# A change to a kernel

A Trainium2 kernel in raw Bass. Each change is traced through the code before it is run; then its result is given, and at the end why.

## The inputs

From the reference program:

~~~python
kernel_name = 'mk_cond_seq_d1_seqx_r4_e2ad25'
~~~

The reference program's inputs, by name, type and shape:

~~~text
x: float32 [2, 1024, 256]
itok_B_34_63: int32 [2]
fside_Bx16xSxS_0: float32 [2, 16, 1024, 1024]
mask_Bx1xSxS_bk0: bool [2, 1, 1024, 1024]
L0_cond_W_ada: float32 [256, 512]
L0_cond_b_ada: float32 [512]
L0_cond_Wq: float32 [256, 256]
L0_cond_bq: float32 [256]
L0_cond_Wk: float32 [256, 256]
L0_cond_bk: float32 [256]
L0_cond_Wv: float32 [256, 256]
L0_cond_bv: float32 [256]
L0_cond_Wo: float32 [256, 256]
L0_cond_bo: float32 [256]
L0_cond_W1: float32 [256, 1024]
L0_cond_b1: float32 [1024]
L0_cond_W2: float32 [1024, 256]
L0_cond_b2: float32 [256]
L0_cond_g2: float32 [256]
L0_cond_beta2: float32 [256]
~~~

## The kernel

This version passes the check below. Parts that the changes do not touch are left out, as marked.

~~~python
import math
from contextlib import ExitStack
import numpy as np
import concourse.bass as bass
from concourse import mybir
P = 128
B, S, D, H, F = 2, 1024, 256, 16, 1024
HD = D // H
U = B * H
T = S // P
DC = D // P
FC = F // P
GT = 4
GN = GT * P
NG = S // GN
MASKS_BESIDE = -(-B * S // P // (B * NG - 1))
QK = 2 * DC
LEAD = 2
VW = 32
QUADS = 4
QW = S // QUADS
STORED = (2, 3)
STAGED = 4
EPS = 1e-5
MASKED = -3.0e38
NO_KEY = 1.5e38
PE_MASKED = (6,)
POOL_MASKED = [t for t in range(T) if t not in PE_MASKED]
ACT_TILES = (2, 5)
MAGIC = 1.5 * 2.0**23
TWO_PI_1 = 6.28125
TWO_PI_2 = round((2 * math.pi - TWO_PI_1) * 2**20) / 2**20
TWO_PI_3 = 2 * math.pi - TWO_PI_1 - TWO_PI_2
PI_BELOW = 3.1415925
F32 = mybir.dt.float32
F32R = mybir.dt.float32r
BF16 = mybir.dt.bfloat16
U8 = mybir.dt.uint8
I32 = mybir.dt.int32
ALU = mybir.AluOpType
ACT = mybir.ActivationFunctionType
def layer_kernel(nc, a, out):
    q_parts = nc.dram_tensor("q_parts", (U, 2, HD, S), F32, kind="Internal").ap()
    k_parts = nc.dram_tensor("k_parts", (U, 3, HD, S), F32, kind="Internal").ap()
    x1_dram = nc.dram_tensor("x1_dram", (B, S, D), F32, kind="Internal").ap()
    ctx = ExitStack()
    with ctx:
        def sb(name, shape, dt=F32):
            return ctx.enter_context(nc.sbuf_tensor(name, shape, dt))
        def sem(name):
            return ctx.enter_context(nc.semaphore(name))
        def wait_apart(engine, *waits):
            targets = [(semaphore, engine.to_reg(value)) for semaphore, value in waits]
            engine.wait_ge(consts_in, 16 * len(const_loads))
            for semaphore, register in targets:
                engine.wait_ge(semaphore, register)
        def as_row(name, n):
            return a[name].rearrange("(o n) -> o n", o=1).broadcast_to([P, n])
        def as_columns(name):
            return a[name].rearrange("(c p) -> p c", p=P)
        def as_chunks(name):
            return a[name].rearrange("(c p) n -> p c n", p=P)
        early = ctx.enter_context(ExitStack())
        def early_sb(name, shape, dt=F32):
            return early.enter_context(nc.sbuf_tensor(name, shape, dt))
        ident, ident_bf = sb("ident", [P, P]), sb("ident_bf", [P, P], BF16)
        v_all = sb("v_all", [P, U, T, HD])
        ctx_all = sb("ctx_all", [P, B, T, D])
        q_st = sb("q_st", [P, 2, S], F32R)
        k_st = sb("k_st", [P, 2, S], F32R)
        v_st = sb("v_st", [P, 2, T, VW])
        raw_ctx = sb("raw_ctx", [P, QW])
        neg_max = sb("neg_max", [P, 2, T])
        inv_sum = sb("inv_sum", [P, QW // P, QUADS])
        cols = sb("cols", [P, 2 * FC + 2 * DC])
        t_i, t_bf = sb("t_i", [P, B], I32), sb("t_bf", [P, B], BF16)
        w_o = early_sb("w_o", [P, DC, D])
        w_1 = early_sb("w_1", [P, DC, F])
        w_2 = early_sb("w_2", [P, FC, D])
        neg_mask = early_sb("neg_mask", [P, B, T, S], BF16)
        ring = early_sb("ring", [P, T, S])
        big = early_sb("big", [P, 2, T, S])
        banks = ctx.enter_context(nc.psum_tensor("banks", [P, 8, 512], F32))
        big_words = big[:, :, :, :].rearrange("p a t s -> p (a t s)")
        taken = [0]
        def carve(*shape, dt=F32):
            n = int(np.prod(shape)) // (4 if dt == U8 else 1)
            flat = big_words[:, taken[0]:taken[0] + n]
            taken[0] += n
            assert taken[0] <= 2 * T * S
            if dt != F32:
                flat = flat.bitcast(dt)
            if len(shape) == 1:
                return flat
            names = "abc"[:len(shape)]
            sizes = dict(zip(names[1:], shape[1:]))
            return flat.rearrange(f"p ({' '.join(names)}) -> p {' '.join(names)}", **sizes)
        def over(row, n):
            return row.rearrange("p (o k) -> p o k", o=1).broadcast_to([P, n, row.shape[-1]])
        x1 = ctx_all
        mask_u8 = [carve(T, S, dt=U8) for _ in range(B)]
        w_q, w_k, w_v = (carve(DC, D) for _ in range(3))
        w_ada = carve(DC, 2 * D)
        mod = carve(B, 2 * D)
        silu_wide = carve(DC * B, P)
        assert taken[0] == T * S
        qk_parts = [carve(2, GN, dt=F32R) for _ in range(QK)]
        xT = [carve(DC, GN) for _ in range(NG)]
        qk_f32 = [carve(GN) for _ in range(2)]
        b_v = carve(D)
        b_ada = carve(2 * D)
        small = carve(32)
        freqs, b_q, b_k, b_qs = small[:, 0:1], small[:, 1:3], small[:, 3:5], small[:, 5:7]
        t_f, t_q, t_hi, t_lo = small[:, 8:10], small[:, 10:12], small[:, 12:14], small[:, 14:16]
        angle, turns, silu, e_neg = small[:, 16:20], small[:, 20:24], small[:, 24:28], small[:, 28:32]
        stats = carve(B, T, 6)
        mean_var = carve(B, T, 2)
        rstd = carve(B, T)
        consts_in, w_in, ffn_w_in = sem("consts_in"), sem("w_in"), sem("ffn_w_in")
        x_in_ready = [sem(f"x_in_ready{b}") for b in range(B)]
        x1_saved = sem("x1_saved")
        early_in, w_ada_in = sem("early_in"), sem("w_ada_in")
        mask_in, mask_done = [sem(f"mask_in{b}") for b in range(B)], sem("mask_done")
        angle_ready, sin_ready, en_ready = sem("angle_ready"), sem("sin_ready"), sem("en_ready")
        silu_ready, ada_ready = sem("silu_ready"), sem("ada_ready")
        var_ready, std_ready, x1_ready = sem("var_ready"), sem("std_ready"), sem("x1_ready")
        xT_ready, xT_saved = sem("xT_ready"), sem("xT_saved")
        qk_ready, qk_copied, qk_split = sem("qk_ready"), sem("qk_copied"), sem("qk_split")
        parts_saved = [sem(f"parts_saved{i}") for i in range(QK)]
        v_ready, v_saved, b_qs_ready = sem("v_ready"), sem("v_saved"), sem("b_qs_ready")
        dve_step, pool_step, fixed_ready = sem("dve_step"), sem("pool_step"), sem("fixed_ready")
        bias_in = [sem(f"bias_in{t}") for t in range(T)]
        shifted = sem("shifted")
        stacks_in = [sem(f"stacks_in{i}") for i in range(2)]
        def load_bias(sp, u, t):
            sp.dma_start(ring[:, t, :], a["bias"][u, t * P:(t + 1) * P, :]).then_inc(bias_in[t], 16)
        def load_stacks(sp, u, parity):
            for r in range(2):
                rows = slice(2 * HD * r, 2 * HD * (r + 1))
                for src, dst in ((q_parts[u, :, :, :], q_st), (k_parts[u, r:r + 2, :, :], k_st)):
                    sp.dma_start(dst[rows, parity, :].bitcast(F32), src.rearrange("a d s -> (a d) s"))\
                      .then_inc(stacks_in[parity], 16)
        def stored_parts(n, groups):
            return 16 * STORED[n // DC] * (1 + groups)
        early_loads = [(t_i[:, :], as_row("itok", B)), (freqs, a["freqs"].rearrange("(p o) -> p o", o=1))]
        const_loads = [
# ... lines 147 to 156 left out
        def project_v(pe, k):
            for i in range(2):
                pe.wait_ge(v_saved, 2 * k + i + 1)
                for j in range(2):
                    t = 2 * i + j
                    for kc in range(DC):
                        last = nc.tensor.matmul(banks[:, 4 + i, j * D:(j + 1) * D],
                                                xT[k % 2][:, kc, t * P:(t + 1) * P], w_v[:, kc, :],
                                                start=(kc == 0), stop=(kc == DC - 1))
                last.then_inc(v_ready, 1)
        def save_v(dve, k):
            b, g = divmod(k, NG)
            for i in range(2):
                dve.wait_ge(v_ready, 2 * k + i + 1)
                kt = g * GT + 2 * i
                nc.vector.tensor_tensor(
                    v_all[:, b * H:(b + 1) * H, kt:kt + 2, :].rearrange("p h t d -> p t h d"),
                    banks[:, 4 + i, :].rearrange("p (t h d) -> p t h d", t=2, h=H),
                    over(b_v, 2).rearrange("p t (h d) -> p t h d", h=H),
                    ALU.add).then_inc(v_saved, 1)
        block = ctx.enter_context(nc.Block())
        @block.sync
        def _(sp):
# ... lines 180 to 182 left out
            for b in range(B):
                sp.dma_start(x1[:, b, :, :], a["x"][b, :, :].rearrange("(t p) d -> p t d", p=P))\
                  .then_inc(x_in_ready[b], 16)
                for dst, src in (const_loads if b == 0 else []):
                    sp.dma_start(dst, src, allow_slow_non_contiguous=True).then_inc(consts_in, 16)
            for b in range(B):
                sp.dma_start(mask_u8[b], a["mask"][b, :, :].rearrange("(t p) k -> p t k", p=P))\
                  .then_inc(mask_in[b], 16)
            def store_x1(k):
                b, g = divmod(k, NG)
                sp.wait_ge(x1_ready, k + 1)
                sp.dma_start(x1_dram[b, g * GN:(g + 1) * GN, :].rearrange("(c p) d -> p c d", p=P),
                             x1[:, b, g * GT:(g + 1) * GT, :]).then_inc(x1_saved, 16)
# ... lines 196 to 215 left out
        def _(pool):
            for w, name in ((w_q, "Wq"), (w_k, "Wk"), (w_v, "Wv")):
                pool.dma_start(w, as_chunks(name)).then_inc(w_in, 16)
            pool.memset(q_st[:, :, :].bitcast(F32), 0.0)
            pool.memset(k_st[:, :, :].bitcast(F32), 0.0)
            pool.memset(v_st[:, :, :, :], 0.0).then_inc(pool_step, 1)
            pool.wait_ge(pool_step, 1)
            pool.memset(v_st[:, :, :, HD:HD + 1], 1.0)
            pool.wait_ge(consts_in, 16 * len(const_loads))
            pool.tensor_copy(ident_bf[:, :], ident[:, :]).then_inc(fixed_ready, 1)
            for dst, src in ffn_loads:
                pool.dma_start(dst, src, allow_slow_non_contiguous=True).then_inc(ffn_w_in, 16)
        @block.scalar
        def _(act):
# ... lines 230 to 233 left out
            def deviation(b):
                act.wait_ge(var_ready, b + 1)
                act.activation(rstd[:, b, :], mean_var[:, b, :, 1], ACT.Sqrt).then_inc(std_ready, 1)
# ... lines 237 to 239 left out
            def copy_xT(k):
                act.wait_ge(xT_ready, k + 1)
                for c in range(DC):
                    act.activation(xT[k % 2][:, c, :], banks[:, c, :], ACT.Copy).then_inc(xT_saved, 1)
            def convert_mask(first, end):
                for i in range(first, min(end, T * B)):
                    if i % T == 0:
                        act.wait_ge(mask_in[i // T], 16)
                    act.activation(neg_mask[:, i // T, i % T, :], mask_u8[i // T][:, i % T, :], ACT.Copy,
                                   scale=MASKED).then_inc(mask_done, 1)
            copy_xT(0)
            act.wait_ge(b_qs_ready, 1)
            for k in range(B * NG):
                b, g = divmod(k, NG)
                for n in range(QK):
# ... lines 255 to 259 left out
                    convert_mask(MASKS_BESIDE * k + n, MASKS_BESIDE * k + n + 1)
                if g == 0 and b + 1 < B:
                    deviation(b + 1)
                if k + 1 < B * NG:
# ... lines 264 to 268 left out
        def _(dve):
            steps = [0]
            def step(instruction):
                instruction.then_inc(dve_step, 1)
                steps[0] += 1
                dve.wait_ge(dve_step, steps[0])
            dve.sem_inc(qk_split, 2)
            dve.sem_inc(v_saved, 2)
            dve.sem_inc(shifted, LEAD)
            for n in range(QK):
                dve.sem_inc(parts_saved[n], stored_parts(n, 0))
            dve.wait_ge(early_in, 16 * len(early_loads))
            step(nc.vector.tensor_copy(t_f, t_i[:, :]))
# ... lines 282 to 294 left out
            for part in (TWO_PI_1, TWO_PI_2, TWO_PI_3):
                step(nc.vector.scalar_tensor_tensor(angle, turns, -part, angle, ALU.mult, ALU.add))
            step(nc.vector.tensor_scalar(angle[:, B:], angle[:, B:], math.pi / 2, None, ALU.add))
            nc.vector.tensor_scalar(angle, angle, PI_BELOW, -PI_BELOW, ALU.min, ALU.max)\
              .then_inc(angle_ready, 1)
            def moments(b):
                dve.wait_ge(x_in_ready[b], 16)
                for t in range(T):
                    last = nc.vector.bn_stats(stats[:, b, t, :], x1[:, b, t, :])
                return last
            def variance(b):
                step(moments(b))
                for t in range(T):
                    last = nc.vector.bn_aggr(mean_var[:, b, t, :], stats[:, b, t, :])
                step(last)
                nc.vector.tensor_scalar(mean_var[:, b, :, 1], mean_var[:, b, :, 1], EPS, None, ALU.add)\
                  .then_inc(var_ready, 1)
            dve.wait_ge(en_ready, 1)
            step(nc.vector.tensor_scalar(e_neg, e_neg, 1.0, None, ALU.add))
            step(nc.vector.reciprocal(e_neg, e_neg))
            step(nc.vector.tensor_tensor(silu, silu, e_neg, ALU.mult))
            nc.vector.tensor_copy(silu_wide, silu.rearrange("p (c o) -> p c o", o=1)
                                  .broadcast_to([P, DC * B, P])).then_inc(silu_ready, 1)
            dve.wait_ge(consts_in, 16 * len(const_loads))
            nc.vector.tensor_scalar(b_qs, b_q, HD ** -0.5, None, ALU.mult).then_inc(b_qs_ready, 1)
            variance(0)
            def modulate(k):
                b, g = divmod(k, NG)
                tiles = range(g * GT, (g + 1) * GT)
                if g == 0:
                    dve.wait_ge(std_ready, b + 1)
                    step(nc.vector.reciprocal(rstd[:, b, :], rstd[:, b, :]))
                    dve.wait_ge(ada_ready, b + 1)
                    step(nc.vector.tensor_tensor(mod[:, b, :], banks[:, 6 + b, :], b_ada, ALU.add))
                    step(nc.vector.tensor_scalar(mod[:, b, 0:D], mod[:, b, 0:D], 1.0, None, ALU.add))
                for t in tiles:
                    last = nc.vector.scalar_tensor_tensor(
                        x1[:, b, t, :], x1[:, b, t, :], mean_var[:, b, t, 0:1], mod[:, b, 0:D],
                        ALU.subtract, ALU.mult)
                step(last)
                for t in tiles:
                    last = nc.vector.scalar_tensor_tensor(
                        x1[:, b, t, :], x1[:, b, t, :], rstd[:, b, t:t + 1], mod[:, b, D:2 * D],
                        ALU.mult, ALU.add)
                last.then_inc(x1_ready, 1)
            modulate(0)
            for k in range(B * NG):
                b, g = divmod(k, NG)
                if g == 0 and b + 1 < B:
                    variance(b + 1)
                if k + 1 < B * NG:
                    modulate(k + 1)
                for n in range(QK):
                    dve.wait_ge(qk_copied, 2 + QK * k + n + 1)
                    dve.wait_ge(parts_saved[n], stored_parts(n, k))
                    hi, lo = (qk_parts[n][:, i, :] for i in range(2))
                    step(nc.vector.tensor_copy(hi, qk_f32[n % 2]))
                    nc.vector.tensor_tensor(lo, qk_f32[n % 2], hi.bitcast(F32), ALU.subtract)\
                      .then_inc(qk_split, 1)
                if k + 1 < B * NG:
                    save_v(dve, k)
        @block.tensor
        def _(pe):
            pe.sem_inc(xT_saved, DC)
            pe.sem_inc(qk_copied, 2)
            pe.wait_ge(silu_ready, 1)
            pe.wait_ge(w_ada_in, 16)
            for i in range(B):
                for c in range(DC):
                    last = nc.tensor.matmul(banks[:, 6 + i, :], silu_wide[:, c * B + i, :], w_ada[:, c, :],
                                            start=(c == 0), stop=(c == DC - 1))
                last.then_inc(ada_ready, 1)
            pe.wait_ge(consts_in, 16 * len(const_loads))
            def transpose_x1(k):
                b, g = divmod(k, NG)
                pe.wait_ge(x1_ready, k + 1)
                pe.wait_ge(xT_saved, DC * k + DC)
                for c in range(DC):
                    for i in range(GT):
                        last = nc.tensor.transpose(banks[:, c, i * P:(i + 1) * P],
                                                   x1[:, b, g * GT + i, c * P:(c + 1) * P], ident[:, :])
                last.then_inc(xT_ready, 1)
            transpose_x1(0)
            pe.wait_ge(w_in, 16 * 3)
            for k in range(B * NG):
                for n in range(QK):
                    w, c = (w_q, w_k)[n // DC], n % DC
                    pe.wait_ge(qk_copied, QK * k + n + 1)
                    for kc in range(DC):
                        if n == 0:
                            pe.wait_ge(xT_saved, DC + DC * k + kc + 1)
                        last = nc.tensor.matmul(banks[:, 2 + n % 2, :], w[:, kc, c * P:(c + 1) * P],
                                                xT[k % 2][:, kc, :], start=(kc == 0), stop=(kc == DC - 1))
                    last.then_inc(qk_ready, 1)
                if k + 1 < B * NG:
                    transpose_x1(k + 1)
                    project_v(pe, k)
        masked = sem("masked")
        scores_ready = sem("scores_ready")
        probs_ready = sem("probs_ready")
        pt_ready = [sem(f"pt_ready{i}") for i in range(2)]
        pt_saved = [sem(f"pt_saved{i}") for i in range(2)]
        v_staged = sem("v_staged")
        pv_done = sem("pv_done")
        raw_saved = sem("raw_saved")
        back_ready = sem("back_ready")
        inv_ready, ctx_stored = sem("inv_ready"), sem("ctx_stored")
        pts = [big[:, i, :, :] for i in range(2)]
        HALF = T // 2
        ctxT_ready = sem("ctxT_ready")
        out_back = banks[:, 7, 0:QW].rearrange("p (i j w) -> p i j w", i=QW // P, j=QUADS)
        def save_raw(act, u):
            act.wait_ge(pv_done, u + 3)
            act.wait_ge(back_ready, u + 1)
            act.activation(raw_ctx[:, :], banks[:, 6, 0:QW], ACT.Copy).then_inc(raw_saved, 1)
        def back(pe, u):
            pe.wait_ge(raw_saved, u + 2)
            pe.wait_ge(ctx_stored, u + 1)
            for i in range(QW // P):
                last = nc.tensor.transpose(banks[:, 7, i * P:(i + 1) * P],
                                           raw_ctx[:, i * P:(i + 1) * P], ident[:, :])
            last.then_inc(back_ready, 1)
        def invert_sums(dve, u):
            dve.wait_ge(back_ready, u + 2)
            nc.vector.reciprocal(inv_sum[:, :, :], out_back[:, :, :, HD]).then_inc(inv_ready, 1)
        def normalise(dve, u):
            dve.wait_ge(inv_ready, u + 1)
            dst = ctx_all[:, bass.ds(u // H, 1), :, bass.ds((u % H) * HD, HD)]\
                .rearrange("p o (j i) d -> p (o i) j d", i=QW // P)
            nc.vector.tensor_tensor(
                dst, out_back[:, :, :, 0:HD],
                inv_sum[:, :, :].rearrange("p i (j o) -> p i j o", o=1)
                .broadcast_to([P, QW // P, QUADS, HD]),
                ALU.mult).then_inc(ctx_stored, 1)
        def transpose_ctx(pe, k):
            b, g = divmod(k, NG)
            for c in range(DC):
                for i in range(GT):
                    last = nc.tensor.transpose(banks[:, DC * g + c, i * P:(i + 1) * P],
                                               ctx_all[:, b, g * GT + i, c * P:(c + 1) * P], ident[:, :])
            last.then_inc(ctxT_ready, 1)
        def head_pairs(engine, first, end, emit):
            assert first % 2 == 0 and end % 2 == 0
            with engine.Fori(0, (end - first) // 2) as i:
                for parity in range(2):
                    emit(2 * i + first + parity, parity)
        @block.sync
        def _(sp):
            def head(u, parity, ahead=True):
                for t in range(T):
                    sp.wait_ge(pt_ready[1], T + T * u - T + t + 1)
                    load_bias(sp, u, t)
                    if t == 5 and ahead:
                        sp.wait_ge(scores_ready, T * u)
                        load_stacks(sp, u + 1, 1 - parity)
            for n in range(QK):
                sp.wait_ge(parts_saved[n], stored_parts(n, NG * B))
            head(1, 1)
            head_pairs(sp, 2, U - 2, head)
            head(U - 2, 0)
            head(U - 1, 1, ahead=False)
        @block.gpsimd
        def _(pool):
            def head(u, parity):
                for t in POOL_MASKED:
                    pool.wait_ge(bias_in[t], 16 * u + 16)
                    pool.tensor_tensor(
                        ring[:, t, :], ring[:, t, :],
                        neg_mask[:, bass.ds(u // H, 1), t, :].rearrange("p o k -> p (o k)"),
                        ALU.add).then_inc(masked, 1)
            pool.wait_ge(mask_done, T)
            head_pairs(pool, 0, H, head)
            pool.wait_ge(mask_done, T * B)
            head_pairs(pool, H, U, head)
        @block.vector
        def _(dve):
            def shift(u, parity, t):
                s = 2 * (t % 2)
                if t in PE_MASKED:
                    in_ring = (bias_in[t], 16 * u + 16)
                else:
                    in_ring = (masked, len(POOL_MASKED) * u + POOL_MASKED.index(t) + 1)
                wait_apart(dve, (scores_ready, T * u + t + 1), in_ring)
                nc.vector.tensor_tensor_reduce(
                    out=ring[:, t, :], in0=banks[:, s:s + 2, :].rearrange("p b n -> p (b n)"),
                    in1=ring[:, t, :], scale=-1.0, scalar=NO_KEY, op0=ALU.add, op1=ALU.min,
                    accum_out=neg_max[:, parity, t:t + 1]).then_inc(shifted, 1)
            def head(u, parity, normalises=True, ahead=True):
                for t in range(T):
                    if t == 0:
                        dve.wait_ge(pv_done, u + 1)
                    if t + LEAD < T:
                        shift(u, parity, t + LEAD)
                    elif ahead:
                        shift(u + 1, 1 - parity, t + LEAD - T)
                    if t not in ACT_TILES:
                        dve.wait_ge(pt_ready[1], T + T * u + t + 1)
                        nc.vector.tensor_copy(pts[parity][:, HALF:T, t * P:(t + 1) * P],
                                              banks[:, 5, :].rearrange("p (k q) -> p k q", k=HALF))\
                          .then_inc(pt_saved[1], 1)
                    if t == 4 and normalises:
                        invert_sums(dve, u - 2)
                    if t == 5 and normalises:
                        normalise(dve, u - 2)
            dve.wait_ge(x1_saved, 16 * NG * B)
            dve.sem_inc(ctx_stored, 1)
            for t in range(LEAD):
                shift(0, 0, t)
            save_v(dve, B * NG - 1)
            head(0, 0, normalises=False)
            head(1, 1, normalises=False)
            head_pairs(dve, 2, U - 2, head)
            head(U - 2, 0)
            head(U - 1, 1, ahead=False)
            invert_sums(dve, U - 2)
            normalise(dve, U - 2)
        @block.scalar
        def _(act):
            def exponentials(u, parity, t):
                act.wait_ge(shifted, LEAD + T * u + t + 1)
                act.activation(ring[:, t, :], ring[:, t, :], ACT.Exp, scale=-1.0,
                               bias=neg_max[:, parity, t:t + 1]).then_inc(probs_ready, 1)
            def head(u, parity, saves=True, ahead=True):
                for t in range(T):
                    if t + 1 < T:
                        exponentials(u, parity, t + 1)
                    elif ahead:
                        exponentials(u + 1, 1 - parity, 0)
                    if t == 0:
                        act.wait_ge(pv_done, u + 1)
                        if saves:
                            save_raw(act, u - 2)
                    if t == 4:
                        act.activation(
                            v_st[:, parity, :, 0:HD],
                            v_all[:, bass.ds(u, 1), :, :].rearrange("p o t d -> p (o t) d"),
                            ACT.Copy).then_inc(v_staged, 1)
                    for half in range(2 if t in ACT_TILES else 1):
                        act.wait_ge(pt_ready[half], T * half + T * u + t + 1)
                        act.activation(pts[parity][:, half * HALF:(half + 1) * HALF, t * P:(t + 1) * P],
                                       banks[:, 4 + half, :].rearrange("p (k q) -> p k q", k=HALF),
                                       ACT.Copy).then_inc(pt_saved[half], 1)
            act.sem_inc(raw_saved, 1)
            for i in range(2):
                act.sem_inc(pt_saved[i], 1)
            exponentials(0, 0, 0)
            head(0, 0, saves=False)
            head(1, 1, saves=False)
            head_pairs(act, 2, U - 2, head)
            head(U - 2, 0)
            head(U - 1, 1, ahead=False)
            save_raw(act, U - 2)
        @block.tensor
        def _(pe):
            def scores(u, parity, t, b):
                s = 2 * (t % 2)
                if t == 0:
                    pe.wait_ge(stacks_in[parity], 64 * (u // 2) + 64)
                pe.wait_ge(shifted, T * u + t + 1)
                if t in PE_MASKED:
                    for c in range(S // 512):
                        nc.tensor.matmul(banks[:, s + c, :], ident_bf[:, :],
                                         neg_mask[:, b, t, c * 512:(c + 1) * 512], start=True, stop=False)
                for c in range(S // 512):
                    last = nc.tensor.matmul(banks[:, s + c, :], q_st[:, parity, t * P:(t + 1) * P],
                                            k_st[:, parity, c * 512:(c + 1) * 512],
                                            start=t not in PE_MASKED, stop=True)
                last.then_inc(scores_ready, 1)
            def transposes(u, t):
                pe.wait_ge(probs_ready, T * u + t + 1)
                for half in range(2):
                    pe.wait_ge(pt_saved[half], T * u + t + 1)
                    for k in range(HALF):
                        kt = half * HALF + k
                        last = nc.tensor.transpose(banks[:, 4 + half, k * P:(k + 1) * P],
                                                   ring[:, t, kt * P:(kt + 1) * P], ident[:, :])
                    last.then_inc(pt_ready[half], 1)
            def values(u, parity, kt):
                if kt == 0:
                    for half in range(2):
                        pe.wait_ge(pt_saved[half], T * u + T + 1)
                    pe.wait_ge(v_staged, u + 1)
                    pe.wait_ge(raw_saved, u + 1)
                for j in range(QUADS):
                    last = nc.tensor.matmul(banks[VW * j:VW * (j + 1), 6, 0:QW], v_st[:, parity, kt, :],
                                            pts[parity][:, kt, j * QW:(j + 1) * QW],
                                            start=(kt == 0), stop=(kt == T - 1))
                if kt == T - 1:
                    last.then_inc(pv_done, 1)
            def head(u, parity, b, ahead=True, before=2):
                for t in range(T):
                    if t + LEAD < T:
                        scores(u, parity, t + LEAD, b)
                    elif ahead:
                        scores(u + 1, 1 - parity, t + LEAD - T, b)
                    transposes(u, t)
                    if t == 1 and before >= 2:
                        back(pe, u - 2)
                    if before >= 1 and t % 2:
                        values(u - 1, 1 - parity, t - 1)
                        values(u - 1, 1 - parity, t)
            pe.sem_inc(pt_ready[1], T)
            pe.sem_inc(pv_done, 2)
            pe.sem_inc(back_ready, 1)
            pe.wait_ge(xT_saved, DC + DC * NG * B)
            scores(0, 0, 0, 0)
            pe.wait_ge(qk_copied, 2 + QK * NG * B)
            scores(0, 0, 1, 0)
            project_v(pe, B * NG - 1)
            pe.wait_ge(v_saved, 2 + 2 * NG * B)
            pe.wait_ge(fixed_ready, 1)
            pe.wait_ge(mask_done, T)
            head(0, 0, 0, before=0)
            for n in range(QK):
                pe.wait_ge(parts_saved[n], stored_parts(n, NG * B))
            head(1, 1, 0, before=1)
            head_pairs(pe, 2, H, lambda u, parity: head(u, parity, 0))
            pe.wait_ge(mask_done, T * B)
            head_pairs(pe, H, U - 2, lambda u, parity: head(u, parity, 1))
            head(U - 2, 0, 1)
            head(U - 1, 1, 1, ahead=False)
            back(pe, U - 2)
            pe.wait_ge(shifted, LEAD + T * U)
            pe.wait_ge(ctx_stored, 1 + H)
            for k in range(NG):
                transpose_ctx(pe, k)
            for kt in range(T):
                values(U - 1, 1, kt)
        early.close()
        gated_1 = [sb(f"gated_1_{part}", [P, FC, GN], F32R) for part in ("hi", "lo")]
        w_1_hi, w_2_hi = sb("w_1_hi", [P, DC, F], F32R), sb("w_2_hi", [P, FC, D], F32R)
        w_o_hi, w_o_lo = sb("w_o_hi", [P, DC, D], F32R), sb("w_o_lo", [P, DC, D], F32R)
        w_1_lo, w_2_lo = sb("w_1_lo", [P, DC, F], F32R), sb("w_2_lo", [P, FC, D], F32R)
        sig = sb("sig", [P, 2, GN])
        unsplit = sb("unsplit", [P, STAGED, GN])
        spare = sb("spare", [P, GN])
        hT_hi, hT_lo = (sb(f"hT_{part}", [P, B, NG * DC, GN], F32R) for part in ("hi", "lo"))
        gated_0 = [sb(f"gated_0_{part}", [P, FC, GN], F32R) for part in ("hi", "lo")]
        b_o, b_2 = sb("b_o", [P, D])[:, :], sb("b_2", [P, D])[:, :]
        stats3, mean_var3 = sb("stats3", [P, B * T, 6]), sb("mean_var3", [P, B * T, 2])
        rstd3, shift3 = sb("rstd3", [P, B * T]), sb("shift3", [P, B * T])
        gated_hi, gated_lo = zip(gated_0, gated_1)
        ctxT_hi = q_st[:, :, :].rearrange("p a (c n) -> p (a c) n", n=GN)
        ctxT_lo = k_st[:, :, :].rearrange("p a (c n) -> p (a c) n", n=GN)
        x2 = v_all[:, :, :, :].rearrange("p u t d -> p (u t d)").rearrange("p (b t d) -> p b t d", b=B, t=T)
        xn = ctx_all
        rows_in = sem("rows_in")
        x1_back = [sem(f"x1_back{b}") for b in range(B)]
        w_hi_ready, w_o_split, w_1_split, w_2_split = (sem(n) for n in ("w_hi_ready", "w_o_split", "w_1_split",
                                                                        "w_2_split"))
        ctxT_hi_ready, ctxT_lo_ready = sem("ctxT_hi_ready"), sem("ctxT_lo_ready")
        x1_biased, proj_ready, x2_ready = sem("x1_biased"), sem("proj_ready"), sem("x2_ready")
        var3_ready, std3_ready, shift3_ready = sem("var3_ready"), sem("std3_ready"), sem("shift3_ready")
        xn_ready = sem("xn_ready")
        hT_ready, hT_saved, hT_split = sem("hT_ready"), sem("hT_saved"), sem("hT_split")
        up_ready, sig_ready, gated_ready = sem("up_ready"), sem("sig_ready"), sem("gated_ready")
        gated_hi_ready, gated_split = sem("gated_hi_ready"), sem("gated_split")
        down_ready, x2_biased, y_ready = sem("down_ready"), sem("x2_biased"), sem("y_ready")
        stored, dve_step3, b_1s_ready = sem("stored"), sem("dve_step3"), sem("b_1s_ready")
        GROUPS = B * NG
        UP_BANKS = 4
        EXACT = ((0, 0), (0, 1), (1, 0))
        def of_batch(tensor, b, first, n):
            return tensor[:, bass.ds(b, 1), first:first + n, :].rearrange("p o t d -> p (o t) d")
        @block.sync
        def _(sp):
            sp.wait_ge(x1_saved, 16 * NG * B)
            for b in range(B):
                sp.wait_ge(v_staged, H * (b + 1))
                sp.dma_start(x2[:, b, :, :], x1_dram[b, :, :].rearrange("(t p) d -> p t d", p=P))\
                  .then_inc(x1_back[b], 16)
            sp.wait_ge(scores_ready, T * U)
            sp.wait_ge(masked, len(POOL_MASKED) * U)
            for dst, name in ((b_o, "bo"), (b_2, "b2")):
                sp.dma_start(dst, as_row(name, D)).then_inc(rows_in, 16)
            with sp.Fori(0, B) as b:
                for g in range(NG):
                    sp.wait_ge(y_ready, 2 + 2 * NG * b + 2 * g + 2)
                    sp.dma_start(out[b, g * GN:(g + 1) * GN, :].rearrange("(c p) d -> p c d", p=P),
                                 of_batch(x2, b, g * GT, GT)).then_inc(stored, 16)
            sp.wait_ge(stored, 16 * B * NG)
        @block.gpsimd
        def _(pool):
            pool.wait_ge(rows_in, 2 * 16)
            def add_rows(k, row, done):
                x2_g = x2[:, k // NG, (k % NG) * GT:(k % NG + 1) * GT, :]
                pool.tensor_tensor(x2_g, x2_g, over(row, GT), ALU.add).then_inc(done, 1)
            for k in range(GROUPS):
                pool.wait_ge(x1_back[k // NG], 16)
                add_rows(k, b_o, x1_biased)
            pool.wait_ge(pt_ready[1], T + T * U)
            pool.wait_ge(w_hi_ready, 2)
            pool.tensor_tensor(w_1_lo[:, :, :], w_1[:, :, :], w_1_hi[:, :, :].bitcast(F32), ALU.subtract)\
                .then_inc(w_1_split, 1)
            pool.wait_ge(w_hi_ready, 3)
            pool.tensor_tensor(w_2_lo[:, :, :], w_2[:, :, :], w_2_hi[:, :, :].bitcast(F32), ALU.subtract)\
                .then_inc(w_2_split, 1)
            for k in range(GROUPS):
                pool.wait_ge(xn_ready, k + 1)
                add_rows(k, b_2, x2_biased)
            pool.sem_inc(gated_split, STAGED)
            with pool.Fori(0, B) as b:
                for g in range(NG):
                    for f in range(FC):
                        pool.wait_ge(gated_hi_ready, FC * NG * b + FC * g + f + 1)
                        pool.tensor_tensor(gated_lo[g][:, f, :], unsplit[:, f % STAGED, :],
                                           gated_hi[g][:, f, :].bitcast(F32), ALU.subtract)\
                            .then_inc(gated_split, 1)
        @block.scalar
        def _(act):
            act.wait_ge(ffn_w_in, 16 * len(ffn_loads))
            act.wait_ge(masked, len(POOL_MASKED) * U)
            act.wait_ge(scores_ready, T * U)
            act.activation(w_o_hi[:, :, :], w_o[:, :, :], ACT.Copy).then_inc(w_hi_ready, 1)
            def copy_ctxT(k):
                act.wait_ge(ctxT_ready, k + 1)
                for c in range(DC):
                    i = DC * (k % NG) + c
                    act.activation(ctxT_hi[:, i, :], banks[:, i, :], ACT.Copy).then_inc(ctxT_hi_ready, 1)
            def normalise_x2(k):
                b, g = divmod(k, NG)
                tiles = range(GT * k, GT * (k + 1))
                act.wait_ge(var3_ready, k + 1)
                act.activation(rstd3[:, tiles[0]:tiles[-1] + 1], mean_var3[:, tiles[0]:tiles[-1] + 1, 1],
                               ACT.Sqrt).then_inc(std3_ready, 1)
                act.wait_ge(shift3_ready, k + 1)
                for t in tiles:
                    last = act.activation(xn[:, b, t - b * T, :], x2[:, b, t - b * T, :], ACT.Identity,
                                          scale=rstd3[:, t:t + 1], bias=shift3[:, t:t + 1])
                last.then_inc(xn_ready, 1)
            def copy_hT(k):
                act.wait_ge(hT_ready, k + 1)
                for c in range(DC):
                    i = DC * (k % NG) + c
                    if k > 0:
                        act.wait_ge(hT_split, DC * (k - 1) + c + 1)
                    for dst in (unsplit[:, c, :], hT_hi[:, k // NG, i, :]):
                        last = act.activation(dst, banks[:, 4 * (k // NG) + i, :], ACT.Identity,
                                              scale=g_2[:, c:c + 1], bias=beta_2[:, c:c + 1])
                    last.then_inc(hT_saved, 1)
            def split_weight(hi, w):
                act.activation(hi[:, :, :], w[:, :, :], ACT.Copy).then_inc(w_hi_ready, 1)
# ... lines 737 to 753 left out
            act.wait_ge(b_1s_ready, 1)
            act.sem_inc(sig_ready, 2)
            with act.Fori(0, B) as b:
                for n in range(NG * FC + 1):
# ... lines 758 to 769 left out
        def _(dve):
            steps = [0]
            def step(instruction):
                instruction.then_inc(dve_step3, 1)
                steps[0] += 1
                dve.wait_ge(dve_step3, steps[0])
            def split_ctxT(k):
                for c in range(DC):
                    i = DC * (k % NG) + c
                    dve.wait_ge(ctxT_hi_ready, DC * k + c + 1)
                    nc.vector.tensor_tensor(ctxT_lo[:, i, :], banks[:, i, :], ctxT_hi[:, i, :].bitcast(F32),
                                            ALU.subtract).then_inc(ctxT_lo_ready, 1)
            def add_and_norm(k):
# ... lines 783 to 804 left out
                nc.vector.scalar_tensor_tensor(shift3[:, tiles[0]:tiles[-1] + 1],
                                               mean_var3[:, tiles[0]:tiles[-1] + 1, 0], -1.0, root,
                                               ALU.mult, ALU.mult).then_inc(shift3_ready, 1)
            dve.sem_inc(gated_ready, UP_BANKS)
            dve.sem_inc(x2_ready, 4)
            dve.sem_inc(y_ready, 2)
            dve.wait_ge(w_hi_ready, 1)
            nc.vector.tensor_tensor(w_o_lo[:, :, :], w_o[:, :, :], w_o_hi[:, :, :].bitcast(F32), ALU.subtract)\
              .then_inc(w_o_split, 1)
            def split_hT(k):
                for c in range(DC):
                    i = DC * (k % NG) + c
                    dve.wait_ge(hT_saved, DC * k + c + 1)
                    nc.vector.tensor_tensor(hT_lo[:, k // NG, i, :], unsplit[:, c, :],
                                            hT_hi[:, k // NG, i, :].bitcast(F32), ALU.subtract)\
                      .then_inc(hT_split, 1)
# ... lines 821 to 836 left out
            with dve.Fori(0, B) as b:
# ... lines 838 to 845 left out
                for g in range(NG):
                    dve.wait_ge(x2_biased, NG * b + g + 1)
                    for i in range(2):
                        dve.wait_ge(down_ready, 2 * NG * b + 2 * g + i + 1)
                        pair = of_batch(x2, b, g * GT + 2 * i, 2)
                        nc.vector.tensor_tensor(
                            pair, banks[:, UP_BANKS + i, :].rearrange("p (c d) -> p c d", c=2), pair,
                            ALU.add).then_inc(y_ready, 1)
        @block.tensor
        def _(pe):
            def project(k):
                g = k % NG
                pe.wait_ge(ctxT_lo_ready, DC * k + DC)
                for i in range(2):
                    pe.wait_ge(x2_ready, 2 * k + i + 1)
                    for j in range(2):
                        t = 2 * i + j
                        for n, (left, right) in enumerate(EXACT):
                            for kc in range(DC):
                                last = nc.tensor.matmul(
                                    banks[:, 4 + 2 * g + i, j * D:(j + 1) * D],
                                    (ctxT_hi, ctxT_lo)[left][:, DC * g + kc, t * P:(t + 1) * P],
                                    (w_o_hi, w_o_lo)[right][:, kc, :],
                                    start=(n == 0 and kc == 0), stop=(n == len(EXACT) - 1 and kc == DC - 1))
                    last.then_inc(proj_ready, 1)
            back(pe, U - 1)
            def transpose_xn(k):
                b, g = divmod(k, NG)
                pe.wait_ge(xn_ready, k + 1)
                for c in range(DC):
                    for i in range(GT):
                        last = nc.tensor.transpose(banks[:, 4 * b + DC * g + c, i * P:(i + 1) * P],
                                                   xn[:, b, g * GT + i, c * P:(c + 1) * P], ident[:, :])
                last.then_inc(hT_ready, 1)
            pe.wait_ge(w_o_split, 1)
            project(0)
            pe.wait_ge(raw_saved, 1 + U)
            pe.wait_ge(ctx_stored, 1 + U)
            pe.wait_ge(ctxT_lo_ready, DC * NG)
            transpose_ctx(pe, 2)
# ... lines 886 to 897 left out
            with pe.Fori(0, B) as b:
                for g in range(NG):
                    pe.wait_ge(hT_split, DC * NG * b + DC * NG)
                    for f in range(FC):
                        pe.wait_ge(gated_ready, FC * NG * b + FC * g + f + 1)
                        for n, (left, right) in enumerate(EXACT):
                            for kc in range(DC):
                                h = (hT_hi, hT_lo)[right][:, bass.ds(b, 1), DC * g + kc, :]
                                last = nc.tensor.matmul(
                                    banks[:, f % UP_BANKS, :], (w_1_hi, w_1_lo)[left][:, kc, f * P:(f + 1) * P],
                                    h.rearrange("p o n -> p (o n)"),
                                    start=(n == 0 and kc == 0), stop=(n == len(EXACT) - 1 and kc == DC - 1))
                        last.then_inc(up_ready, 1)
                pe.wait_ge(hT_split, DC * GROUPS)
                for g in range(NG):
                    pe.wait_ge(gated_split, STAGED + FC * NG * b + FC * g + FC)
                    for i in range(2):
                        pe.wait_ge(y_ready, 2 * NG * b + 2 * g + i + 1)
                        for j in range(2):
                            t = 2 * i + j
                            for n, (left, right) in enumerate(EXACT):
                                for f in range(FC):
                                    last = nc.tensor.matmul(
                                        banks[:, UP_BANKS + i, j * D:(j + 1) * D],
                                        (gated_hi[g], gated_lo[g])[left][:, f, t * P:(t + 1) * P],
                                        (w_2_hi, w_2_lo)[right][:, f, :],
                                        start=(n == 0 and f == 0),
                                        stop=(n == len(EXACT) - 1 and f == FC - 1))
                        last.then_inc(down_ready, 1)
_INS = {
# ... lines 928 to 933 left out
def kernel(**inputs):
# ... lines 935 to 938 left out
    arrays["mask"] = arrays["mask"].reshape(B, S, S)
    half = D // 2
    arrays["freqs"] = np.exp(np.arange(half, dtype=np.float32) * np.float32(-math.log(10000.0) / (half - 1)))
    arrays["ident"] = np.eye(P, dtype=np.float32)
    nc = bacc.Bacc("TRN2", target_bir_lowering=False, num_devices=1)
    aps = {n: nc.dram_tensor(f"in_{n}", v.shape, mybir.dt.from_np(v.dtype), kind="ExternalInput").ap()
           for n, v in arrays.items()}
    out = nc.dram_tensor("out_x", (B, S, D), F32, kind="ExternalOutput").ap()
    layer_kernel(nc, aps, out)
    r = run_bass_kernel_spmd(nc, [{f"in_{n}": v for n, v in arrays.items()}], core_ids=[0])
    return r.results[0]["out_x"]
~~~

## The check

Each version is built for the chip and then run in the instruction-level simulator with its race detector on. The run must end, and the outputs must be finite and agree with the reference within bounds. A version can fail by a data race, a semaphore race, a deadlock, NaN or inf, wrong values, a read of memory that it has not written, or a refusal by the build. The simulator fills memory that was never written with NaN and refuses most reads of bytes that still belong to an earlier tile.

## Change 1, to the kernel above

~~~diff
--- before.py
+++ after.py
@@ -402,7 +402,9 @@
         pts = [big[:, i, :, :] for i in range(2)]
         HALF = T // 2
         ctxT_ready = sem("ctxT_ready")
-        out_back = banks[:, 7, 0:QW].rearrange("p (i j w) -> p i j w", i=QW // P, j=QUADS)
+        out_back = banks[:, 6, QW:2 * QW].rearrange("p (i j w) -> p i j w", i=QW // P, j=QUADS)
+        def pt_bank(half, t):
+            return (7 if t % 2 else 4, 5)[half]
         def save_raw(act, u):
             act.wait_ge(pv_done, u + 3)
             act.wait_ge(back_ready, u + 1)
@@ -411,7 +413,7 @@
             pe.wait_ge(raw_saved, u + 2)
             pe.wait_ge(ctx_stored, u + 1)
             for i in range(QW // P):
-                last = nc.tensor.transpose(banks[:, 7, i * P:(i + 1) * P],
+                last = nc.tensor.transpose(banks[:, 6, QW + i * P:QW + (i + 1) * P],
                                            raw_ctx[:, i * P:(i + 1) * P], ident[:, :])
             last.then_inc(back_ready, 1)
         def invert_sums(dve, u):
@@ -490,7 +492,7 @@
                     if t not in ACT_TILES:
                         dve.wait_ge(pt_ready[1], T + T * u + t + 1)
                         nc.vector.tensor_copy(pts[parity][:, HALF:T, t * P:(t + 1) * P],
-                                              banks[:, 5, :].rearrange("p (k q) -> p k q", k=HALF))\
+                                              banks[:, pt_bank(1, t), :].rearrange("p (k q) -> p k q", k=HALF))\
                           .then_inc(pt_saved[1], 1)
                     if t == 4 and normalises:
                         invert_sums(dve, u - 2)
@@ -532,11 +534,11 @@
                     for half in range(2 if t in ACT_TILES else 1):
                         act.wait_ge(pt_ready[half], T * half + T * u + t + 1)
                         act.activation(pts[parity][:, half * HALF:(half + 1) * HALF, t * P:(t + 1) * P],
-                                       banks[:, 4 + half, :].rearrange("p (k q) -> p k q", k=HALF),
+                                       banks[:, pt_bank(half, t), :].rearrange("p (k q) -> p k q", k=HALF),
                                        ACT.Copy).then_inc(pt_saved[half], 1)
             act.sem_inc(raw_saved, 1)
-            for i in range(2):
-                act.sem_inc(pt_saved[i], 1)
+            act.sem_inc(pt_saved[0], 2)
+            act.sem_inc(pt_saved[1], 1)
             exponentials(0, 0, 0)
             head(0, 0, saves=False)
             head(1, 1, saves=False)
@@ -566,13 +568,13 @@
                     pe.wait_ge(pt_saved[half], T * u + t + 1)
                     for k in range(HALF):
                         kt = half * HALF + k
-                        last = nc.tensor.transpose(banks[:, 4 + half, k * P:(k + 1) * P],
+                        last = nc.tensor.transpose(banks[:, pt_bank(half, t), k * P:(k + 1) * P],
                                                    ring[:, t, kt * P:(kt + 1) * P], ident[:, :])
                     last.then_inc(pt_ready[half], 1)
             def values(u, parity, kt):
                 if kt == 0:
                     for half in range(2):
-                        pe.wait_ge(pt_saved[half], T * u + T + 1)
+                        pe.wait_ge(pt_saved[half], T * u + T + 2 - half)
                     pe.wait_ge(v_staged, u + 1)
                     pe.wait_ge(raw_saved, u + 1)
                 for j in range(QUADS):
~~~

### Trace

1. Hunks in order.
- `out_back` moves from bank 7, columns 0:256, to bank 6, columns 256:512 (`QW` = 1024/4 = 256). New `pt_bank(half, t)`: half 0 uses bank 4 for even t and 7 for odd t; half 1 always uses 5.
- `back`: its two transposes write bank 6, columns 256:384 and 384:512.
- DVE `head`: the copy reads `pt_bank(1, t)` = 5.
- ACT `head`: the copy reads `pt_bank(half, t)`.
- Initial increments: `pt_saved[0]` by 2, `pt_saved[1]` by 1.
- PE `transposes`: writes `pt_bank(half, t)`.
- `values`: waits for `T*u+T+2` on half 0 and `T*u+T+1` on half 1.

2. Operands. `pt_bank(1, t)` evaluates `(…, 5)[1]` = 5, so the DVE copy is unchanged. In `out_back` the 256 columns split as i=2, j=4, w=32, the same as before. `raw_ctx` column block i still lands in block i of `out_back`. The transposes write 128 fp32 columns inside one 2 KiB bank. The closure names exist before the PE, ACT and DVE blocks use them.

3. Is half 0 correctly double buffered? PE: `pe.wait_ge(pt_saved[half], T * u + t + 1)`. With 2 given at the start, u=0, t=0 needs 1 and t=1 needs 2, so both run with no save. t=2 needs 3, so tile 0 is saved from bank 4 before bank 4 is overwritten. u=1, t=0 needs 9, so seven saves are done (tiles 0 to 6), and bank 4 was last used by tile 6. u=1, t=1 needs 10, so eight saves are done, including tile 7 of bank 7. At u=31, t=7 the need is 256, so 254 saves are done; the last is tile 5, the earlier user of bank 7. ACT alone increments `pt_saved[0]`, in order. This closes.

4. Is `values` still held until every part is stored? For u=0 the half 0 target is 10, which is 2 plus all eight saves. Half 1 needs 9, which is 1 plus eight. At u=31 they need 258 and 257, the final counts. When `values(u-1,…,0)` is reached at t=1 of `head(u)`, the target is `T*u+2`, meaning `T*u` saves, which ACT can make without PE going further. No circular wait appears.

5. First use of bank 7 by a half 0 transpose, u=0, t=1. Earlier bank 7 held the ada result of batch 1, read in `modulate` by `banks[:, 6 + b, :]` before `x1_ready` reached 3. PE waited for that in `transpose_x1(2)`. The ordering closes. `project_v` uses banks 4 and 5 and PE waits `v_saved, 2 + 2 * NG * B`. That closes too.

6. Does sharing bank 6 break accumulation? PE order in `head(u)` at t=1 is `transposes(u,1)`, `back(pe, u - 2)`, `values(u-1,…,0)`, `values(u-1,…,1)`, then two more values at each of t=3, 5, 7. The group of u-2 ended at t=7 of `head(u-1)`. So `back` falls between groups. The start matmul of kt=0 clears only bits over the bank, not data, so columns 256:512 survive, and the later matmuls address columns 0:256 only. Numbers stay right in this respect.

7. Is the data of group u-2 read before it is disturbed? `save_raw` waits `pv_done, u + 3` and `values` waits `raw_saved, u + 1` (that is, for the group before). `back` waits `raw_saved, u + 2`, so ACT's read of bank 6 has finished before `back` writes bank 6. ACT also waits `back_ready, u + 1`, which keeps `raw_ctx` safe. ACT against PE in bank 6 closes.

8. Is DVE's read of `out_back` kept apart from PE's writes of bank 6? DVE reads twice: `nc.vector.reciprocal(inv_sum[:, :, :], out_back[:, :, :, HD])` at t=4, and the multiply in `normalise` at t=5. PE writes `banks[VW * j:VW * (j + 1), 6, 0:QW]` in `values`. Take u=2, the first head with both.
- PE t=1: `back(0)` raises `back_ready` to 2, then `values(1,…,0)` and `values(1,…,1)` write bank 6. PE t=3: `values(1,…,2)` and `values(1,…,3)`.
- DVE t=4: its copy waited `pt_ready[1]` ≥ 8+16+5 = 29, which is `transposes(2,4)`, issued after those four. MATMULs on PE complete in program order, so these four are finished before DVE's reciprocal.
- PE t=5: `scores(2,7)` waits `shifted` ≥ 24, or 22 real shifts, tiles 0 to 5 of u=2. DVE did the last at its t=3. `transposes(2,5)` waits `probs_ready` ≥ 22, `pt_saved[0]` ≥ 22 and `pt_saved[1]` ≥ 22. The latter is met by DVE's copy of tile 4, issued before `invert_sums`. Then `values(1,…,4)` and `values(1,…,5)` have no wait at all, since `if kt == 0:` guards every one.
- DVE t=5: `shift(2, …, 7)` waits `scores_ready` for `scores(2,7)`, which PE issued before `transposes(2,5)`. Tile 5 is an ACT tile, so DVE has no copy, and `normalise(0)` follows.

9. Could some semaphore tie the two anyway? `ctx_stored` is awaited by PE only in the next `back`, and `inv_ready` never by PE. PE t=6 waits `shifted` for tile 6, given at DVE t=4, before the reciprocal, and `probs_ready` for tile 6. So neither `values(1,…,4)` nor `values(1,…,5)` is ordered with `normalise(0)`, and the reciprocal is unordered with them too. Both touch bank 6 on all four quadrants: `out_back` covers all 128 partitions, and `values` writes quadrants 0 to 3.

10. Do the disjoint columns save it? The Trainium skill's PSUM page says that a TensorE write and a VectorE access in the same bank and quadrant at one time raise PSUM_COLLISION whatever the columns, and that colliding reads return wrong data. Before the change `out_back` had bank 7 to itself in this phase, so the same missing wait was harmless.

11. Tail. After `back(pe, U - 2)` PE waits `shifted, LEAD + T * U` and `ctx_stored, 1 + H`, runs `transpose_ctx` in banks 0 to 3, then `values(U - 1, 1, kt)` writes bank 6. DVE does `invert_sums(U-2)` and `normalise(U-2)` there. The count 17 does not include head 30's store, so this is the same fault again. `back(pe, U - 1)` waits `ctx_stored, U`, so that write is ordered with the earlier reads. Project banks 4 and 5 are free by the waits of `values`; before later projections PE waits `ctx_stored, 1 + U`. Part of the following code is left out and is not judged.

12. Weighing. The double buffering and its counts hold, with no deadlock or unwritten read. The fault met first is at u=2: DVE reads bank 6, columns 256:512, while PE accumulates into columns 0:256 of the same bank with nothing ordering them. No bytes overlap, so it shows only as a PSUM bank conflict. The forecast is a race report of that kind.

Verdict before the run: it fails with a data race (chance of passing: 13 in 100).

### Result

The version failed with a data race.

~~~text
PsumBankConflict: PSUM bank conflict (core 0): PE WRITE(banks) and the earlier DVE READ(banks) both use PSUM bank 6, partitions 0-31, and nothing orders them: the earlier instruction is DVE instruction #198 and engine PE is only synchronized with DVE instructions through #197.
Prior Instruction I-1232 : DVE Reciprocal wait:S[back_ready]>=R[DVE_tmp_1167] out=[dt.float32@inv_sum_set:[[8, 128], [1, 8]]] in=[dt.float32@banks_set+3344:[[4096, 128], [32, 8]]]  update:S[inv_ready]++1
Current Instruction I-2329 :  PE Matmult out=[dt.float32@banks_set+3072:[[4096, 32], [1, 256]]] in=[dt.float32@big_set+12288:[[16384, 128], [1, 256]], dt.float32@v_st_set+384:[[512, 128], [1, 32]]] start_tensor_calc=False stop_tensor_calc=False tile_size=(128, 32) tile_position=(0, 0) 
~~~

## Trying a fix

Steps 8 to 10 found it. The PE Matmult is `values` in bank 6 (`banks_set+3072`, columns 0:256); the earlier DVE #198 is the reciprocal in `invert_sums` (`+3344`, column 256+16). PE knows DVE only through #197. Step 11's tail has the same slip.

~~~diff
--- before.py
+++ after.py
@@ -495,7 +495,6 @@
                                               banks[:, pt_bank(1, t), :].rearrange("p (k q) -> p k q", k=HALF))\
                           .then_inc(pt_saved[1], 1)
-                    if t == 4 and normalises:
+                    if t == 1 and normalises:
                         invert_sums(dve, u - 2)
-                    if t == 5 and normalises:
                         normalise(dve, u - 2)
             dve.wait_ge(x1_saved, 16 * NG * B)
@@ -578,4 +577,5 @@
                     pe.wait_ge(v_staged, u + 1)
                     pe.wait_ge(raw_saved, u + 1)
+                    pe.wait_ge(ctx_stored, u + 1)
                 for j in range(QUADS):
                     last = nc.tensor.matmul(banks[VW * j:VW * (j + 1), 6, 0:QW], v_st[:, parity, kt, :],
~~~

`values(u-1)` now waits for `ctx_stored` ≥ u, hence `normalise(u-2)`; the tail's `values(31)` waits for 32. The new risk is deadlock: DVE must normalise before `shift(u, 4)`, whose scores PE issues after the wait. At t=1 its copy needs only `transposes(u,1)`, and `back(u-2)` precedes the wait, so no cycle appears. The initial 1 serves `values(0)`. ACT's next read of bank 6 follows through `pv_done`. Left-out tail code remains a small risk. Chance of passing: 88 in 100.

The patched version passed the check.

The run confirms that the wait on `ctx_stored` in `values` and the earlier `normalise` pass together; neither hunk ran alone, and the patched version was not run on a chip. The patch cures the fault, in the tail too, and keeps the alternating banks of half 0. It gives up the overlap in which PE accumulated head u-1 while DVE still normalised head u-2.

## Why change 1 failed

The deciding rule, from the result and the Trainium skill's PSUM page, is that engines are kept apart per bank and quadrant, even at disjoint columns. The page reports wrong read data when a TensorE write meets a VectorE read, so on a chip the read data could be wrong where the two overlap in time. In the original kernel `out_back` lay in bank 7 and `values` wrote bank 6.

The trace in hindsight. The forecast was right, by the right cause. Step 8 decided it: the `pt_saved[1]` count of 22 ends at the tile 4 copy, just before the reciprocal, and `values(1,…,4)` has no wait.

Step 9 is false in "`ctx_stored` is awaited by PE only in the next `back`": PE also waits `ctx_stored, 1 + H` and `ctx_stored, 1 + U`. Neither lies between the pair, so the finding stands.

The failing run settles only the reciprocal's pair; the printed message names neither the `normalise` pair of step 8 nor the tail pair of step 11, which follow from the printed code. In the patched version the wait at `kt == 0` orders all of them.

To carry over. When a change moves a buffer into unused columns of a PSUM bank, list every other engine's access to that bank on the same 32-partition quadrants and find the waits that order each pair, because disjoint columns do not separate them. Take the last semaphore count the writer has seen and check whether it covers the reader itself or only the instruction before it.
